# A change to a kernel

A Trainium2 kernel in raw Bass. Each change is traced through the code before it is run; then its result is given, and at the end why.

## The inputs

From the reference program:

~~~python
kernel_name = 'mk_early_fusion_d1_tok_img768_r4_ad33c6'
~~~

The reference program's inputs, by name, type and shape:

~~~text
x: float32 [4, 3, 64, 64]
txt: float32 [4, 128, 192]
L0_tok_W0: float32 [64, 48]
L0_tok_b0: float32 [64]
L0_tok_W1: float32 [64, 192]
L0_tok_b1: float32 [64]
L0_tok_W2: float32 [64, 768]
L0_tok_b2: float32 [64]
L0_tok_Wf: float32 [192, 192]
L0_tok_bf: float32 [192]
L0_tok_idx0: int32 [4096]
L0_tok_idx1: int32 [1024]
L0_tok_idx2: int32 [256]
L0_attn_in_proj_w: float32 [384, 192]
L0_attn_conv_w: float32 [192, 1, 4]
L0_attn_conv_b: float32 [192]
L0_attn_dt_w: float32 [192, 192]
L0_attn_dt_b: float32 [192]
L0_attn_B_w: float32 [16, 192]
L0_attn_C_w: float32 [16, 192]
L0_attn_A_log: float32 [192, 16]
L0_attn_D_param: float32 [192]
L0_attn_out_w: float32 [192, 192]
L0_attn_ln_g: float32 [192]
L0_attn_ln_b: float32 [192]
L0_ffn_Wr: float32 [8, 192]
L0_ffn_Wi: float32 [8, 768, 192]
L0_ffn_bi: float32 [8, 768]
L0_ffn_Wo: float32 [8, 192, 768]
L0_ffn_bo: float32 [8, 192]
~~~

## The kernel

This version passes the check below. Parts that the changes do not touch are left out, as marked.

~~~python
from contextlib import ExitStack
import concourse.bass as bass
import numpy as np
from concourse import mybir
F32 = mybir.dt.float32
BF16 = mybir.dt.bfloat16
I32 = mybir.dt.int32
U32 = mybir.dt.uint32
ALU = mybir.AluOpType
ACT = mybir.ActivationFunctionType
AX_X = mybir.AxisListType.X
P = 128
NB = 4
C = 192
CB = C - P
NJ = 3
L = NJ * P
NT = NJ * NB
EMB = 64
# ... lines 20 to 23 left out
S = 16
K = 4
U = 2 * L
E = 8
# ... lines 28 to 32 left out
W_E = W_DN + FC * C + 2
# ... lines 34 to 40 left out
TOPK = 2
NTOK = NB * L
NX = 4
MT = (TOPK * NTOK + E * (P - 1)) // P
# ... lines 45 to 47 left out
C_ID = 0
C_UP = C_ID + P
C_ROW = C_UP + P
# ... lines 51 to 55 left out
C_TOK = C_IOTA + P
C_PAD = C_TOK + TOPK * NT
C_EPS = C_PAD + 1
C_LOG = C_EPS + 1
N_CST = C_LOG + len(LOG1P_PAIRS)
H_W, H_CB, H_DTB, H_D, H_A = 0, 4, 5, 6, 7
N_CH = H_A + S
def constants():
    c = np.zeros((P, N_CST), np.float32)
    c[:, C_ID:C_ID + P] = np.eye(P)
    c[:, C_UP:C_UP + P] = np.triu(np.ones((P, P)), 1)
    for pair in range(2):
        for part in range(3):
            for s in range(S):
                c[64 * pair + S * part + s, C_ROW + S * pair + s] = 1
        c[64 * pair + S:64 * pair + 3 * S, C_NEG] = -1
        c[64 * pair + 2 * S:64 * pair + 3 * S, C_NEG + 1] = -1
    c[:, C_E8:C_E8 + E] = np.arange(E)
    c[:, C_M12:C_M12 + NT] = P * np.arange(NT)
    c[:, C_MASK:C_MASK + E * NT] = (np.arange(E * NT) % NT != 0)
    c[:, C_IOTA:C_IOTA + P] = np.arange(P)
# ... lines 77 to 83 stand in the diff
def interpolation(n_in, copies):
    pos = np.clip((np.arange(N_IMG) + 0.5) * (n_in / N_IMG) - 0.5, 0, n_in - 1)
    lo = np.floor(pos).astype(int)
    hi = np.minimum(lo + 1, n_in - 1)
    m = np.zeros((n_in, N_IMG), np.float32)
    m[lo, np.arange(N_IMG)] += 1 - (pos - lo)
    m[hi, np.arange(N_IMG)] += pos - lo
    out = np.zeros((copies, n_in, copies, N_IMG), np.float32)
    for k in range(copies):
        out[k, :, k] = m
    return out.reshape(copies * n_in, copies, N_IMG)
def build(nc, d, out):
    with ExitStack() as ctx:
        def sb(name, shape, dt=F32):
            return ctx.enter_context(nc.sbuf_tensor(name, shape, dt))
        def sem(name):
            return ctx.enter_context(nc.semaphore(name))
        cst = sb("cst", [P, N_CST])
        gidx = sb("gidx", [P, G0 + G1 + G2], I32)
# ... lines 103 to 113 left out
        bo = sb("bo", [P, C])
        w_all = sb("w_all", [P, E * W_E])
        h_tok = sb("h_tok", [P, NJ, NB, C])
        xn = sb("xn", [P, NJ, NB, C])
        x_cm = sb("x_cm", [P, 6 * (L + K - 1)])
        u_cm = sb("u_cm", [P, 6 * L])
        z_cm = sb("z_cm", [P, 6 * L])
        dt_cm = sb("dt_cm", [P, 6 * L])
        dtu_cm = sb("dtu_cm", [P, 6 * L])
# ... lines 123 to 129 left out
        b_parts = sb("b_parts", [P, 2, L], BF16)
        a_neg = sb("a_neg", [P, 2, S])
        ones_sq = sb("ones_sq", [P, P])
        stats = sb("stats", [P, NB, 6])
        mv = sb("mv", [P, 3, NT, 2])
        std = sb("std", [P, 3, NT])
        rstd = sb("rstd", [P, 3, NT])
        gate = sb("gate", [P, TOPK, NT])
        gtmp = sb("gtmp", [P, 2, NT])
        tiles = sb("tiles", [P, E])
        ends = sb("ends", [P, E])
        first = sb("first", [P, E])
        logit = sb("logit", [P, NT, E])
# ... lines 143 to 149 stand in the diff
        def early(parts, n):
            nonlocal taken
            taken += n
            assert taken <= (E - LATE) * W_E
            return w_all[0:parts, taken - n:taken]
        g0 = early(P, G0 * 12).rearrange("p (d r) -> p d r", d=G0)
        g1 = early(P, G1 * 48).rearrange("p (d r) -> p d r", d=G1)
        g2 = early(P, G2 * 192).rearrange("p (d r) -> p d r", d=G2)
        r0 = early(P, 384)
        r1 = early(P, 384)
        t0 = early(48, 1024)
        t1 = early(96, 512)
        t2 = early(48, 1024)
# ... lines 163 to 172 left out
        def scan_buffer(n):
# ... lines 174 to 176 left out
            return w_all[:, late - n:late]
# ... lines 178 to 191 left out
        def table(parts, *dims):
            nonlocal used
            size = int(np.prod(dims))
# ... lines 195 to 200 left out
        idf = table(P, NT, TOPK)
        pad_at = table(P, MT)
        hot = table(P, TOPK, NT, E)
# ... lines 204 to 207 left out
        pos_k = table(P, TOPK, NT, E)
        slot_f = table(P, TOPK * NT)
        slot_i = table(P, 3, TOPK * NT).bitcast(I32)
        digit = table(P, 2, TOPK * NT)
        tcmp = table(1, MT, E)
        tex = table(1, MT)
        xf = x_cm[:, 0:NT * C].rearrange("p (t c) -> p t c", t=NT)
        x_in = dt_cm[:, 0:NX * CW].rearrange("p (n c) -> p n c", n=NX)
        xe = u_cm[:, 512:1024].rearrange("p (n c) -> p n c", n=2)
        hid = [u_cm[:, 1024:1792], z_cm[:, 0:F]]
        y_out = u_cm[:, 1792:1792 + 2 * C].rearrange("p (n c) -> p n c", n=2)
        w_now = [x_cm[:, 0:W_E], y_cm[:, 0:W_E]]
        at_lo = [z_cm[:, 0:NT * P].rearrange("p (t s) -> p t s", t=NT),
                 dtu_cm[:, 0:NT * P].rearrange("p (t s) -> p t s", t=NT)]
        at_hi = dtu_cm[:, 1536:1536 + TOPK * NT * MT].rearrange("p (k t m) -> p k t m", k=TOPK, t=NT)
# ... lines 223 to 229 stand in the diff
        u3, z3, dt3, dtu3, y3 = (q3(t[:, 0:6 * L]) for t in (u_cm, z_cm, dt_cm, dtu_cm, y_cm))
# ... lines 231 to 237 stand in the diff
        ld_tok = sem("ld_tok")
        ld_in = sem("ld_in")
        ld_mix = sem("ld_mix")
        ld_exp = sem("ld_exp")
        gath12 = sem("gath12")
        gath0 = [sem("gath0_0"), sem("gath0_1")]
        dve_set = sem("dve_set")
        rearr = sem("rearr")
        coarse_ps = sem("coarse_ps")
        coarse_sb = sem("coarse_sb")
        patch_ps = sem("patch_ps")
        patch_sb = sem("patch_sb")
        fine_ps = sem("fine_ps")
# ... lines 251 to 303 left out
        route = sem("route")
        gate_e = sem("gate_e")
        cnt_ps = sem("cnt_ps")
        tok_ps = sem("tok_ps")
        gt_ps = sem("gt_ps")
        gt_rdy = sem("gt_rdy")
        bo_ps = sem("bo_ps")
        h_final = sem("h_final")
        x_sent = sem("x_sent")
        xin_l = [sem(f"xin_l{q}") for q in range(NX)]
        xe_ps = sem("xe_ps")
        xe_rdy = sem("xe_rdy")
        up_rdy = sem("up_weights")
        dn_rdy = sem("down_weights")
        up_ps = sem("up_ps")
        hid_rdy = sem("hid_rdy")
# ... lines 320 to 335 stand in the diff
            return (t3[:, 0:NB, lo:hi].rearrange("p (b k) n -> p b k n", b=2), t3[:, NB:6, lo:hi])
        def width(n):
            return RUNS[n][1] - RUNS[n][0]
        def chunk(t3, j):
            return t3[:, :, P * j:P * j + P]
        def dt_bank(n):
            w = width(n)
            return (ps[:, 4:6, 0:2 * w].rearrange("p b (k n) -> p b k n", k=2),
                    ps[:, 3 if n < 2 else 4, 0:2 * w].rearrange("p (k n) -> p k n", k=2))
        def xt_bank(n):
            return (7, 6) if n < 2 else (4, 5)
        def bc_bank(n):
            return ps[:, 2 if n < 2 else 5, 0:2 * width(n)]
# ... lines 349 to 364 left out
        def expert_loop(eng, step):
            for i in range(NX):
                step(i, i)
            with eng.Fori(1, (MT - 2) // NX) as m:
                for q in range(NX):
                    step(m * NX + q, q)
            for i in range(NX * ((MT - 2) // NX), MT):
                step(i, i % NX)
# ... lines 373 to 384 left out
        def _(sp):
            sp.dma_start(gidx[:, :], d["gidx"]).then_inc(ld_idx, 16)
            sp.dma_start(h_tok[:, 2, :, :], d["txt"].rearrange("b p c -> p b c")).then_inc(h_ready, 16)
            sp.dma_start(cst[:, :], d["cst"]).then_inc(ld_cst, 16)
            sp.dma_start(ip_a[:, :], d["ip_a"]).then_inc(ld_in, 16)
            for half in range(2):
                sp.dma_start(ip_b[CB * half:CB * half + CB, :], d["ip_b"]).then_inc(ld_in, 16)
            for dst, src in ((chan[:, :, :], d["chan"]), (w1T, d["w1T"]), (w2T, d["w2T"]), (w0T, d["w0T"]),
                             (b12[:, :], d["b12"]), (b0[:, :], d["b0"]), (wf_hi, d["wf_hi"]), (wf_lo, d["wf_lo"]),
                             (i12[0:64, :], d["i1"][0:64, 0:N_IMG]), (i12[64:80, :], d["i2"][0:16, 0:N_IMG])):
                sp.dma_start(dst, src).then_inc(ld_tok, 16)
            sp.dma_start(dw[:, :, :], d["dw"]).then_inc(ld_tok, 16)
            for dst, src in ((bc[:, :, 0:3 * S], d["bc"][:, :, 0, 0:3 * S]), (bc[:, :, 3 * S:4 * S], d["bc"][:, :, 1, 0:S]),
                             (ow[:, :, :], d["ow"]), (wr[:, :, :], d["wr"]), (bo[:, :], d["bo"])):
                sp.dma_start(dst, src).then_inc(ld_mix, 16)
            sp.dma_start(ln_gb[:, :, :], d["ln_gb"].to_broadcast([P, 2, C])).then_inc(ld_mix, 16)
            def store_c(n):
                sp.wait_ge(bc_copied, n + 1)
                lo, hi = RUNS[n]
                for j in range(lo // P, (hi - 1) // P + 1):
                    a, b = max(lo, P * j), min(hi, P * j + P)
                    for half in range(2):
                        sp.dma_start(c_dram.rearrange("(j s) (b t) -> j s b t", j=NJ, b=NB)
# ... lines 408 to 410 left out
            def broadcast_c(at):
                r = at % RING
                if at >= RING:
                    sp.wait_ge(hc_rdy, at - RING + 1)
                sp.dma_start(c_sb[r][:, 0:4 * P], c_dram[at:at + 1, :].to_broadcast([P, 4 * P])).then_inc(c_ready[r], 16)
                for half in range(2):
                    sp.dma_start(c_sb[r][64 * half:64 * half + 64, 4 * P:6 * P],
                                 c_dram[at:at + 1, 2 * P * half:2 * P * half + 2 * P].to_broadcast([64, 2 * P]))\
                        .then_inc(c_ready[r], 16)
            def load_expert(e, piece, pieces):
                w = W_E // pieces
                at = W_E * e + w * piece
                sp.dma_start(w_all[:, at:at + w], d["w_all"][:, at:at + w]).then_inc(ld_exp, 16)
            def send_rows(j):
                sp.wait_ge(xf_rdy, j + 1)
                for c0, c1, src in ((0, C, 0), (C, CW, P)):
                    sp.dma_start(x_dram.rearrange("(b j p) c -> j p b c", b=NB, j=NJ)[j, :, :, c0:c1],
# ... lines 428 to 430 left out
            sp.wait_ge(c_stored, 16 * 4)
# ... lines 432 to 434 left out
            for at in range(RING, STEPS):
                if at == S - 3:
                    store_c(2)
                if at == S:
                    sp.wait_ge(c_stored, 16 * 8)
                broadcast_c(at)
                if at > S and at % S == 13:
                    send_rows(at // S - 1)
                if at == S:
                    sp.wait_ge(xt_ready, 6)
                if at >= S and at % 2 and piece < PIECES * (E - LATE):
                    load_expert(piece // PIECES, piece % PIECES, PIECES)
                    piece += 1
            while piece < PIECES * (E - LATE):
                load_expert(piece // PIECES, piece % PIECES, PIECES)
                piece += 1
            sp.wait_ge(summed, STEPS)
            for e in range(E - LATE, E - 1):
                load_expert(e, 0, 1)
# ... lines 454 to 469 stand in the diff
            def gather(dst, table, col, signal):
                pool.indirect_dma_start(dst, None, d[table], bass.IndirectOffsetOnAxis(
                    ap=gidx[:, col:col + 1].bitcast(U32), axis=0)).then_inc(signal, 16)
            for n in range(G2):
                gather(g2[:, n, :], "pix2", G0 + G1 + n, gath12)
            for n in range(G1):
                gather(g1[:, n, :], "pix1", G0 + n, gath12)
            for n in range(G0):
                gather(g0[:, n, :], "pix0", n, gath0[n // GROUP])
            pool.wait_ge(ld_mix, 16 * N_MIX)
            def add_shift(n):
                pool.wait_ge(xn_ready, n + 1)
                nc.gpsimd.tensor_tensor(h_tok[:, JS[n], :, :], h_tok[:, JS[n], :, :],
                                        ln_gb[:, 1:2, :].to_broadcast([P, NB, C]), ALU.add).then_inc(hb_rdy, 1)
# ... lines 484 to 498 left out
            for k in range(TOPK):
                nc.gpsimd.tensor_tensor(what[:, k, :, 0, :], at_hi[:, k, :, :],
                                        cst[:, C_TOK + NT * k:C_TOK + NT * (k + 1)].rearrange("p (t o) -> p t o", o=1)
                                        .to_broadcast([P, NT, MT]), ALU.mult)
                nc.gpsimd.tensor_tensor(what[:, k, :, 1, :], at_hi[:, k, :, :],
                                        gate[:, k, :].rearrange("p (t o) -> p t o", o=1).to_broadcast([P, NT, MT]),
                                        ALU.mult).then_inc(whats, 1)
            pool.wait_ge(route, ROUTE_TOKENS)
            pool.wait_ge(x_sent, 16 * 2 * NJ)
            def fetch(i):
                pool.indirect_dma_start(x_in[:, i % NX, :], None, x_dram, bass.IndirectOffsetOnAxis(
                    ap=tok_in[:, i:i + 1].bitcast(U32), axis=0)).then_inc(xin_l[i % NX], 16)
            for i in range(NX):
                fetch(i)
            for i in range(MT):
                if i + NX < MT:
                    pool.wait_ge(xe_ps, i + 1)
                    fetch(i + NX)
# ... lines 517 to 531 stand in the diff
                pe.wait_ge(rearr, 1)
                for b in range(NB):
                    mm = nc.tensor.transpose(ps[0:96, 0, P * b:P * b + P], r1[:, 96 * b:96 * b + 96], ident)
                mm.then_inc(coarse_ps, 1)
                for n in range(G2):
                    for b in range(NB):
                        mm = nc.tensor.transpose(ps[0:48, 1 + n, P * b:P * b + P], g2[:, n, 48 * b:48 * b + 48], ident)
                mm.then_inc(coarse_ps, 1)
            def coarse_levels():
                pe.wait_ge(ld_tok, 16 * N_TOK)
                pe.wait_ge(coarse_sb, 3)
                for kh in range(2):
                    nc.tensor.matmul(ps[0:EMB, 0, 0:256], w1T[:, kh, :], t1[:, 256 * kh:256 * kh + 256],
                                     start=(kh == 0), stop=(kh == 1))
                for k in range(GROUP):
                    mm = nc.tensor.matmul(ps[EMB:2 * EMB, 1, 0:64], w2T[:, k, :], t2[:, 64 * k:64 * k + 64],
                                          start=(k == 0), stop=(k == GROUP - 1))
                mm.then_inc(coarse_ps, 1)
            def coarse_rows():
                pe.wait_ge(coarse_sb, 5)
                pe.wait_ge(z_ready, 1)
                for b in range(NB):
                    o = ps[:, 6 + b // 2, C * (b % 2):C * (b % 2) + C]
                    nc.tensor.matmul(o[0:64, :], y12t[0:64, 64 * b:64 * b + 64], wf_hi[0:64, :], start=True, stop=True)
                    mm = nc.tensor.matmul(o[64:80, :], y12t[64:128, 16 * b:16 * b + 16], wf_hi[64:128, :],
                                          start=True, stop=True)
                mm.then_inc(coarse_ps, 1)
            def patch_transposes(jt):
# ... lines 560 to 563 left out
                for b in range(NB):
                    mm = nc.tensor.transpose(ps[0:48, patch_bank(jt)[0], P * b:P * b + P],
                                             r0[:, 48 * (NB * jt + b):48 * (NB * jt + b) + 48], ident)
                mm.then_inc(patch_ps, 1)
# ... lines 568 to 583 left out
            def fused_tokens(jt):
                pe.wait_ge(fine_sb, jt + 1)
                for b in range(NB):
                    mm = nc.tensor.matmul(ps[:, patch_bank(jt)[2] + b // 2, C * (b % 2):C * (b % 2) + C],
                                          ycat_lo[:, P * b:P * b + P], wf_lo, start=False, stop=True, skip_group_check=True)
                mm.then_inc(fused_ps, 1)
            def norm_transposes(n):
# ... lines 591 to 598 left out
                for i in range(2):
                    for pair in range(2):
                        hb = CB * pair
                        mm = nc.tensor.matmul(ps[hb:hb + CB, b64, P * i:P * i + P], xn[:, j, 2 * pair + i, P:C], ident,
                                              start=True, stop=True)
                mm.then_inc(xt_ps, 1)
            def project(xz, bank, n):
# ... lines 606 to 619 left out
                for pair in range(2):
                    hb = CB * pair
                    mm = nc.tensor.matmul(out_high[pair], ip_b[hb:hb + CB, high], xt_b[hb:hb + CB, :],
                                          start=False, stop=True, skip_group_check=True)
                return mm
# ... lines 625 to 636 left out
            def dt_low(n):
# ... lines 638 to 641 left out
                for pair in range(2):
                    hb = 64 * pair
                    mm = nc.tensor.matmul(o[pair], dw[hb:hb + 64, 1, 0:P], u_rows(pair, n)[1],
                                          start=False, stop=True, skip_group_check=True)
                mm.then_inc(dt_ps, 1)
            def dt_high_and_bc(n):
# ... lines 648 to 659 left out
                for k in range(2):
                    for pair in range(2):
                        hb = 64 * pair
                        mm = nc.tensor.matmul(two(ps[hb:hb + 64, bank[k], 0:2 * width(n)]), w[k][1][hb:hb + 64],
                                              u_rows(pair, n)[1], start=False, stop=True, skip_group_check=True)
                    mm.then_inc(dt_ps if k == 0 else bc_ps, 1)
            def keep_warm(n, bank):
                for _ in range(n):
                    nc.tensor.matmul(ps[:, bank, 0:256], ident, cst[:, 0:256], start=True, stop=True)
            pe.wait_ge(ld_cst, 16)
            keep_warm(WARM["input weights"], 0)
# ... lines 671 to 675 left out
            keep_warm(WARM["coarse levels"], 4)
# ... lines 677 to 682 left out
            keep_warm(WARM["fine patches"], 0)
# ... lines 684 to 687 left out
            keep_warm(WARM["normed rows"], 0)
# ... lines 689 to 691 left out
            keep_warm(WARM["convolution"], 0)
# ... lines 693 to 734 left out
            def out_projection(j, i):
# ... lines 736 to 740 left out
                for b in (i, 2 + i):
                    hb = 64 * (b // 2)
                    mm = nc.tensor.matmul(attn_rows(b), y3[hb:hb + 64, 4 + i, P * j:P * j + P], ow[hb:hb + 64, 1, :],
                                          start=False, stop=True, skip_group_check=True)
                if i == 1:
                    mm.then_inc(attn_ps, 1)
            def router_transposes(j):
# ... lines 748 to 750 left out
                for i in range(2):
                    for pair in range(2):
                        hb = CB * pair
                        mm = nc.tensor.matmul(ps[hb:hb + CB, 5, P * i:P * i + P], xf[:, NB * j + 2 * pair + i, P:C], ident,
                                              start=True, stop=True)
                mm.then_inc(xft_ps, 1)
            def router_logits(j, i):
# ... lines 758 to 763 left out
                for pair in range(2):
                    hb = 64 * pair
                    mm = nc.tensor.matmul(o[pair], xft_b[hb:hb + 64, P * i:P * i + P], wr[hb:hb + 64, 1, :],
                                          start=False, stop=True)
                if i == 1:
                    mm.then_inc(logit_ps, 1)
            def filler():
                nc.tensor.matmul(ps[:, 7, 256:512], ident, cst[:, 0:256], start=False, stop=True, skip_group_check=True)
            pe.wait_ge(dve_set, 6)
            skip_term(0)
            for _ in range(WARM["first step"]):
# ... lines 775 to 812 left out
                    elif s not in (2, 4):
                        filler()
                if at >= 2 and (n == 0 or s != 2):
                    sum_states(at - 2)
            sum_states(STEPS - 2)
            residual_rows(2)
            sum_states(STEPS - 1)
            for i in range(2):
                out_projection(2, i)
            keep_warm(WARM["router's rows"], 0)
            router_transposes(2)
            for i in range(2):
                router_logits(2, i)
# ... lines 826 to 840 stand in the diff
                for t in range(NT):
                    mm = nc.tensor.matmul(ps[:, 7, 0:2 * MT], at_lo[k][:, t, :],
# ... lines 843 to 849 stand in the diff
                if is_at_least(i, 2):
                    pe.wait_ge(xe_rdy, i - 1)
                for c in range(2):
                    mm = nc.tensor.transpose(ps[:, p, P * c:P * c + P], x_in[:, q, P * c:P * c + P], ident)
                mm.then_inc(xe_ps, 1)
            def up(i, p):
                pe.wait_ge(xe_rdy, i + 1)
                pe.wait_ge(up_rdy, i + 1)
                if is_at_least(i, 2):
                    pe.wait_ge(hid_rdy, i - 1)
                w = w_now[p]
                for f in range(FC):
                    nc.tensor.matmul(ps[:, 2 + 2 * p + f // 3, P * (f % 3):P * (f % 3) + P],
                                     w[:, W_UA + P * f:W_UA + P * f + P], xe[:, p, 0:P],
                                     start=(f % 3 == 0), stop=False, skip_group_check=True)
                for f in range(FC // 2):
                    for half in range(2):
                        r = slice(CB * half, CB * half + CB)
                        mm = nc.tensor.matmul(ps[:, 2 + 2 * p + half, P * f:P * f + P],
                                              w[r, W_UB + P * f:W_UB + P * f + P], xe[r, p, P:2 * P],
                                              start=False, stop=True, skip_group_check=True)
                mm.then_inc(up_ps, 1)
            def down(i, p):
                pe.wait_ge(hid_rdy, i + 1)
                pe.wait_ge(dn_rdy, i + 1)
                if is_at_least(i, 2):
                    pe.wait_ge(y_rdy, i - 1)
                for f in range(FC):
                    mm = nc.tensor.matmul(ps[:, 6 + p, 0:C], hid[p][:, P * f:P * f + P],
                                          w_now[p][:, W_DN + C * f:W_DN + C * f + C], start=(f == 0), stop=(f == FC - 1))
                mm.then_inc(down_ps, 1)
            x_transposed(0, 0)
            x_transposed(1, 1)
            up(0, 0)
            def expert_tile(i, q):
                p = q % 2
                if is_below(i, MT - 2):
                    x_transposed(i + 2, (q + 2) % NX)
                if is_below(i, MT - 1):
# ... lines 889 to 907 stand in the diff
                act.wait_ge(gath12, 16 * (G2 + G1))
                nc.scalar.activation(r1.rearrange("p (b d c) -> p d b c", b=NB, d=G1),
                                     g1.rearrange("p d (b c) -> p d b c", b=NB), ACT.Copy).then_inc(rearr, 1)
            def load_table(func):
                nc.scalar.activation(warm_act[:, :], cst[:, C_EPS:C_EPS + 1], func)
            def coarse_transposed():
                act.wait_ge(coarse_ps, 1)
                nc.scalar.activation(t1.rearrange("p (k b t) -> p b k t", k=2, b=NB),
                                     ps[0:96, 0, :].rearrange("p (b k t) -> p b k t", b=NB, k=2), ACT.Copy)\
                    .then_inc(coarse_sb, 1)
                act.wait_ge(coarse_ps, 2)
                for n in range(G2):
                    nc.scalar.activation(t2[:, 512 * n:512 * n + 512].rearrange("p (k b t) -> p b k t", k=8, b=NB),
# ... lines 921 to 947 left out
            def fused_tokens(jt):
                act.wait_ge(fused_ps, jt + 1)
                o = patch_bank(jt)[2]
                nc.scalar.activation(h_tok[:, jt, :, :].rearrange("p (h b) c -> p h (b c)", h=2), ps[:, o:o + 2, 0:2 * C],
                                     ACT.Copy).then_inc(fused_sb, 1)
            def deviation(n):
# ... lines 954 to 956 left out
                nc.scalar.activation(std[:, norm, t], mv[:, norm, t, 1], ACT.Sqrt, bias=cst[:, C_EPS:C_EPS + 1])\
# ... lines 958 to 992 left out
            def squares_of(n, start=0, stop=len(LOG1P_PAIRS)):
# ... lines 994 to 996 left out
                for i in range(start, stop):
                    nc.scalar.activation(packed(squares[i], n, 6), dt3[:, :, RUNS[n][0]:RUNS[n][1]], ACT.Square,
                                         bias=cst[:, C_LOG + i:C_LOG + i + 1]).then_inc(square_rdy, 1)
# ... lines 1000 to 1018 left out
            for g in range(2):
                ins = nc.scalar.activation(diag[:, g, :], ident, ACT.Copy, scale=chan[:, g, H_D:H_D + 1])
            ins.then_inc(diag_rdy, 1)
# ... lines 1022 to 1120 left out
            nc.scalar.activation(gate_t, ps[:, 7, 0:NJ * P], ACT.Copy).then_inc(gt_rdy, 1)
            nc.scalar.activation(std[:, 0, 0:1], std[:, 0, 1:2], ACT.Gelu)
            def hidden(i, p):
# ... lines 1124 to 1126 left out
                for f in range(FC):
                    ins = nc.scalar.activation(hid[p][:, P * f:P * f + P],
                                               ps[:, 2 + 2 * p + f // 3, P * (f % 3):P * (f % 3) + P],
                                               ACT.Gelu, bias=w_now[p][:, W_BI + f:W_BI + f + 1])
                ins.then_inc(hid_rdy, 1)
            act.wait_ge(route, ROUTE_SCALES)
            hidden(0, 0)
            def expert_tile(i, q):
                p = q % 2
                if is_below(i, MT - 1):
                    hidden(i + 1, 1 - p)
                act.wait_ge(down_ps, i + 1)
                if is_at_least(i, 2):
                    act.wait_ge(y_sent, 16 * (i - 1))
                nc.scalar.activation(y_out[:, p, :], ps[:, 6 + p, 0:C], ACT.Copy,
                                     scale=gate_s[:, bass.ds(i, 1)]).then_inc(y_rdy, 1)
            expert_loop(act, expert_tile)
        @block.vector
        def _(dve):
# ... lines 1146 to 1149 left out
            def scan_constants():
                rows = cst[:, C_ROW:C_ROW + 2 * S].rearrange("p (u s) -> p u s", u=2)
                v.tensor_copy(pick[:, 0:2, :, :].rearrange("p u s c -> p (u s) c"),
                              cst[:, C_ROW:C_ROW + 2 * S].rearrange("p (n o) -> p n o", o=1)
                              .to_broadcast([P, 2 * S, P])).then_inc(dve_set, 1)
                for half in range(2):
                    v.tensor_copy(pick[:, 2, :, 64 * half:64 * half + 64],
                                  rows[:, half, :].rearrange("p (s o) -> p s o", o=1).to_broadcast([P, S, 64]))\
                        .then_inc(dve_set, 1)
                v.memset(ones_sq[:, :], 1.0).then_inc(dve_set, 1)
                for r in range(RING):
                    ins = v.memset(segments(decay[:, r, :])[:, :, 0:2], 0.0)
                ins.then_inc(dve_set, 1)
            groups = 0
            inverses = 0
            def means(src):
                nonlocal groups
                norm, j = NORMS[groups]
                for b in range(NB):
                    ins = v.bn_stats(stats[:, b, :], src[b])
                ins.then_inc(ln_step, 1)
                groups += 1
                dve.wait_ge(ln_step, groups)
                for b in range(NB):
                    ins = v.bn_aggr(mv[:, norm, NB * j + b, :], stats[:, b, :])
                ins.then_inc(mean_rdy, 1)
# ... lines 1176 to 1186 left out
            def input_means(n):
# ... lines 1188 to 1191 left out
                means([h_tok[:, JS[n], b, :] for b in range(NB)])
            def input_norm(n):
                j = JS[n]
                inverse()
                for b in range(NB):
                    ins = normalise(0, xn[:, j, b, :], h_tok[:, j, b, :], NB * j + b)
                ins.then_inc(xn_ready, 1)
            def linear(n):
                for g in range(2):
                    dve.wait_ge(abs_rdy, 2 * n + g + 1)
                    v.tensor_scalar(run_of(dtu3, n)[g], dt_bank(n)[g], chan[:, g, H_DTB:H_DTB + 1], 0.0,
                                    ALU.add, ALU.max).then_inc(linear_rdy, 1)
            def convolution(n):
                dve.wait_ge(x_out, n + 1)
                lo, hi = RUNS[n]
                for g, q in ((0, slice(0, NB)), (1, slice(NB, 6))):
# ... lines 1208 to 1211 left out
                    for k in range(K - 1):
                        dve.wait_ge(conv_step, at + k + 1)
                        v.scalar_tensor_tensor(y, x3[:, q, lo + k:hi + k], chan[:, g, H_W + k:H_W + k + 1], y,
                                               ALU.mult, ALU.add).then_inc(conv_step, 1)
            def split(n):
                lo, hi = RUNS[n]
                part = b_parts[:, :, lo:hi]
                rows, low = packed(bc_rows, n, 2), packed(rest, n, 2)
                dve.wait_ge(bc_copied, n + 1)
                v.tensor_copy(part, rows).then_inc(split_step, 1)
                dve.wait_ge(split_step, 5 * n + 1)
                v.scalar_tensor_tensor(low, part, cst[:, C_NEG:C_NEG + 1], rows, ALU.mult, ALU.add).then_inc(split_step, 1)
# ... lines 1224 to 1226 left out
                v.scalar_tensor_tensor(low, part, cst[:, C_NEG + 1:C_NEG + 2], low, ALU.mult, ALU.add)\
# ... lines 1228 to 1230 left out
            def softplus(n):
                lo, hi = RUNS[n]
                e, poly, dtu = dt3[:, :, lo:hi], y3[:, :, lo:hi], dtu3[:, :, lo:hi]
                for i, (_, b) in enumerate(LOG1P_PAIRS):
# ... lines 1235 to 1237 left out
                    v.scalar_tensor_tensor(poly, packed(squares[i], n, 6), b, e if i == 0 else poly,
                                           ALU.add, ALU.mult).then_inc(log_step, 1)
                dve.wait_ge(log_step, 4 * n + 4)
                dve.wait_ge(linear_rdy, 2 * n + 2)
                v.scalar_tensor_tensor(e, poly, LOG1P_SCALE, dtu, ALU.mult, ALU.add).then_inc(dt_rdy, 1)
# ... lines 1243 to 1260 left out
            for p in range(2):
                ins = v.memset(segments(wide(p))[:, :, 0:2], 0.0)
            ins.then_inc(lead_set, 1)
            softplus(1)
            def state_step(at):
# ... lines 1266 to 1276 left out
                v.tensor_tensor_scan(states[p], decay[:, at % RING, :], wide(p), 0.0, ALU.mult, ALU.add).then_inc(scanned, 1)
# ... lines 1278 to 1280 left out
            def residual(j):
# ... lines 1282 to 1284 left out
                for b in range(NB):
                    t = NB * j + b
                    ins = v.scalar_tensor_tensor(rr[:, b, :], both[b], mv[:, 1, t, 0:1], ln_gb[:, 0, :],
                                                 ALU.subtract, ALU.mult)
                ins.then_inc(rr_rdy, 1)
                dve.wait_ge(rr_rdy, j + 1)
            def new_h(j):
                inverse()
                for b in range(NB):
                    t = NB * j + b
                    ins = v.scalar_tensor_tensor(h_tok[:, j, b, :], rr[:, b, :], rstd[:, 1, t:t + 1], h_tok[:, j, b, :],
                                                 ALU.mult, ALU.add)
                ins.then_inc(h_new, 1)
                dve.wait_ge(h_new, j + 1)
                means([h_tok[:, j, b, :] for b in range(NB)])
            def router_rows(j):
                inverse()
                for b in range(NB):
                    ins = normalise(2, xf[:, NB * j + b, :], h_tok[:, j, b, :], NB * j + b)
                ins.then_inc(xf_rdy, 1)
            def largest(j):
                dve.wait_ge(logit_rdy, j + 1)
                for t in range(NB * j, NB * j + NB):
                    ins = v.max(top_v[:, t, :], logit[:, t, :])
                ins.then_inc(top_step, 1)
                dve.wait_ge(top_step, 2 * j + 1)
                for t in range(NB * j, NB * j + NB):
                    ins = v.max_index(top_i[:, t, :], top_v[:, t, :], logit[:, t, :])
                ins.then_inc(top_step, 1)
            for at in range(STEPS):
# ... lines 1315 to 1327 left out
                else:
# ... lines 1329 to 1332 left out
                    elif s == 8:
                        if n == 1:
                            dve.wait_ge(hb_rdy, NJ)
# ... lines 1336 to 1346 left out
            dve.wait_ge(top_step, 2 * NJ)
            at_r = 0
            def rt(ins):
                nonlocal at_r
                at_r += 1
                ins.then_inc(route, 1)
                dve.wait_ge(route, at_r)
            rt(v.tensor_copy(idf[:, :, :], top_i[:, :, 0:TOPK]))
            e8 = cst[:, C_E8:C_E8 + E].rearrange("p (o e) -> p o e", o=1).to_broadcast([P, NT, E])
            for k in range(TOPK):
                ins = v.tensor_tensor(hot[:, k, :, :], idf[:, :, k:k + 1].to_broadcast([P, NT, E]), e8, ALU.is_equal)
            rt(ins)
            rt(v.tensor_tensor(cnt[:, :, :].rearrange("p e t -> p t e"), hot[:, 0, :, :], hot[:, 1, :, :], ALU.add))
            rt(v.tensor_tensor(gtmp[:, 0, :], top_v[:, :, 1], top_v[:, :, 0], ALU.subtract))
            assert at_r == ROUTE_EXP
            dve.wait_ge(gate_e, 1)
            rt(v.tensor_scalar(gtmp[:, 1, :], gtmp[:, 0, :], 1.0, None, ALU.add))
            rt(v.reciprocal(gate[:, 0, :], gtmp[:, 1, :]))
            rt(v.tensor_tensor(gate[:, 1, :], gtmp[:, 0, :], gate[:, 0, :], ALU.mult))
            for k in range(TOPK):
                ins = v.tensor_tensor(pos_k[:, k, :, :], hot[:, k, :, :],
                                      gate[:, k, :].rearrange("p (t o) -> p t o", o=1).to_broadcast([P, NT, E]), ALU.mult)
            rt(ins)
            dve.wait_ge(dve_set, 8)
            rt(v.tensor_tensor(gate_e8[:, :, 0:E], pos_k[:, 0, :, :], pos_k[:, 1, :, :], ALU.add))
            assert at_r == ROUTE_GATE, at_r
            dve.wait_ge(cnt_ps, 1)
            tot = ps[:, 6, 0:E * NT]
            runf = run[:, :, :].rearrange("p e t -> p (e t)")
            rt(v.tensor_tensor_scan(runf, cst[:, C_MASK:C_MASK + E * NT], tot, 0.0, ALU.mult, ALU.add))
            m12 = cst[:, C_M12:C_M12 + NT].rearrange("p (o m) -> p o m", o=1).to_broadcast([P, E, NT])
            rt(v.tensor_tensor(cmp12[:, :, :], run[:, :, NT - 1:NT].to_broadcast([P, E, NT]), m12, ALU.is_gt))
            rt(v.tensor_reduce(tiles[:, :], cmp12[:, :, :], AX_X, ALU.add))
# ... lines 1380 to 1386 stand in the diff
            for k in range(TOPK):
                ins = v.tensor_tensor(pos_k[:, k, :, :], hot[:, k, :, :], pos[:, :, :], ALU.mult)
            rt(ins)
            rt(v.tensor_reduce(slot_f, pos_k[:, :, :, :].rearrange("p k t e -> p (k t) e"), AX_X, ALU.add))
            rt(v.tensor_copy(slot_i[:, 0, :], slot_f))
            rt(v.tensor_scalar(slot_i[:, 1, :], slot_i[:, 0, :], 7, None, ALU.logical_shift_right))
            rt(v.tensor_scalar(slot_i[:, 2, :], slot_i[:, 0, :], P - 1, None, ALU.bitwise_and))
            rt(v.tensor_copy(digit[:, :, :], slot_i[:, 1:3, :]))
            dig = digit[:, :, :].rearrange("p d (k t o) -> p d k t o", k=TOPK, o=1)
            iota_m = cst[:, C_IOTA:C_IOTA + MT].rearrange("p (o m) -> p o m", o=1).to_broadcast([P, NT, MT])
            iota_p = cst[:, C_IOTA:C_IOTA + P].rearrange("p (o m) -> p o m", o=1).to_broadcast([P, NT, P])
            for k in range(TOPK):
                ins = v.tensor_tensor(at_hi[:, k, :, :], dig[:, 0, k, :, :].to_broadcast([P, NT, MT]), iota_m, ALU.is_equal)
            rt(ins)
            assert at_r == ROUTE_HI, at_r
            for k in range(TOPK):
                rt(v.tensor_tensor(at_lo[k], dig[:, 1, k, :, :].to_broadcast([P, NT, P]), iota_p, ALU.is_equal))
            t31 = cst[0:P, C_IOTA:C_IOTA + MT].rearrange("p (m o) -> p m o", o=1)[0:1].to_broadcast([1, MT, E])
            rt(v.tensor_tensor(tcmp[:, :, :], ends[0:1, :].rearrange("p (o e) -> p o e", o=1).to_broadcast([1, MT, E]),
                               t31, ALU.is_le))
# ... lines 1407 to 1417 stand in the diff
                e = dve.value_load(texi[0:1, bass.ds(i, 1)], min_val=0, max_val=E - 1)
                if is_at_least(i, 2):
                    dve.wait_ge(hid_rdy, i - 1)
                v.tensor_copy(w_now[p][:, 0:W_DN], w_all[:, bass.ds(e * W_E, W_DN)]).then_inc(up_rdy, 1)
                return e
            def down_weights(i, p, e):
                if is_at_least(i, 2):
                    dve.wait_ge(down_ps, i - 1)
                v.tensor_copy(w_now[p][:, W_DN:W_E], w_all[:, bass.ds(e * W_E + W_DN, W_E - W_DN)]).then_inc(dn_rdy, 1)
            def tokens(i, p):
                dve.wait_ge(xe_ps, i + 1)
                if is_at_least(i, 2):
                    dve.wait_ge(up_ps, i - 1)
                v.tensor_copy(xe[:, p, :], ps[:, p, 0:2 * P]).then_inc(xe_rdy, 1)
            dve.wait_ge(ld_exp, 16 * (PIECES * (E - LATE) + LATE))
            dve.wait_ge(x_sent, 16 * 2 * NJ)
            e = up_weights(0, 0)
            tokens(0, 0)
            down_weights(0, 0, e)
            def expert_tile(i, q):
                p = q % 2
                if is_below(i, MT - 1):
                    tokens(i + 1, 1 - p)
# ... lines 1441 to 1463 stand in the diff
    from concourse import mybir as _mybir
    from concourse.bass_utils import run_bass_kernel_spmd as _run
    a = {n: _np.asarray(v) for n, v in x.items()}
    cat = _np.concatenate
    def patches(p):
        h = 64 // p
        t = a["x"].reshape(4, 3, h, p, h, p).transpose(2, 4, 0, 3, 5, 1)
        return t.reshape(h * h, 4 * p * p * 3)
    def chunks(w):
        return _np.stack([w[0:128], cat([w[128:192], w[128:192]])], axis=1)
    def parts(w):
        return cat([w.T, w.T, w.T, _np.zeros_like(w.T)], axis=1)
# ... lines 1476 to 1478 left out
    d = {
        "pix0": patches(1), "pix1": patches(2), "pix2": patches(4),
        "gidx": cat([a[T + "idx0"].reshape(2, 128, 16).transpose(1, 0, 2).reshape(128, 32),
                     a[T + "idx1"].reshape(64, 2, 8).transpose(1, 0, 2).reshape(128, 8),
                     a[T + "idx2"].reshape(16, 2, 8).transpose(2, 0, 1).reshape(128, 2)], axis=1),
        "txt": a["txt"], "cst": constants(),
# ... lines 1485 to 1489 left out
        "chan": chunks(cat([a[A + "conv_w"].reshape(192, 4), a[A + "conv_b"][:, None], a[A + "dt_b"][:, None],
                            a[A + "D_param"][:, None], a[A + "A_log"]], axis=1)),
        "ip_a": a[A + "in_proj_w"].T[0:128], "ip_b": a[A + "in_proj_w"].T[128:192],
        "dw": chunks(a[A + "dt_w"].T),
        "bc": chunks(_np.stack([parts(a[A + "B_w"]), parts(a[A + "C_w"])], axis=1)),
        "ow": chunks(a[A + "out_w"].T), "wr": chunks(a[M + "Wr"].T),
        "ln_gb": _np.stack([a[A + "ln_g"], a[A + "ln_b"]])[None],
        "w_all": cat([
# ... lines 1498 to 1501 left out
            _np.zeros((128, 8, 2), _np.float32)], axis=2).reshape(128, -1),
        "bo": cat([cat([a[M + "bo"], _np.zeros((24, 192), _np.float32)])] * 4),
# ... lines 1504 to 1506 left out
    for name, v in d.items():
        v = _np.ascontiguousarray(v)
        arrays["in_" + name] = v
        args[name] = nc.dram_tensor("in_" + name, v.shape, _mybir.dt.from_np(v.dtype), kind="ExternalInput").ap()
    out = nc.dram_tensor("out_0", (4, 384, 192), F32, kind="ExternalOutput").ap()
# ... lines 1512 to 1514 left out
~~~

## The check

Each version is built for the chip and then run in the instruction-level simulator with its race detector on. The run must end, and the outputs must be finite and agree with the reference within bounds. A version can fail by a data race, a semaphore race, a deadlock, NaN or inf, wrong values, a read of memory that it has not written, or a refusal by the build. The simulator fills memory that was never written with NaN and refuses most reads of bytes that still belong to an earlier tile. The race detector takes semaphore waits and drains, with what follows from them, as order. Queue order serves between TensorE's matmuls and transposes, except in the row-tile case below; on another engine it does not order a compute instruction's write after an earlier compute instruction's read, whatever the distance. It also counts as data races, when nothing orders them, two engines on one PSUM bank and 32-partition quadrant, reads included; two matmuls from different row tiles of one tiling mode into one bank and quadrant; and two Pool instructions in which different Q7 cores both read or both write the same 16 partitions, the cores being counted from each operand's start partition. A wait on an engine's compute instruction covers its earlier compute instructions. Most reads of SBUF or PSUM bytes last written under another tensor's name are refused, padding included.

## Change 1, to the kernel above

~~~diff
--- before.py
+++ after.py
@@ -77,7 +77,7 @@
     j, b = np.divmod(np.arange(NT), NB)
     for k in range(TOPK):
         c[:, C_TOK + NT * k:C_TOK + NT * (k + 1)] = TOPK * (np.arange(P)[:, None] + L * b + P * j) + k + 1
-    c[:, C_PAD] = TOPK * NTOK + np.arange(P) + 1
+    c[:, C_PAD] = TOPK * (NTOK + np.arange(P)) + 1
     c[:, C_EPS] = EPS
     c[:, C_LOG:] = [a for a, _ in LOG1P_PAIRS]
     return c
@@ -143,7 +143,7 @@
         top_v = sb("top_v", [P, NT, 8])
         top_i = sb("top_i", [P, NT, 8], U32)
         tok_in = sb("tok_in", [P, MT], I32)
-        tok_out = sb("tok_out", [P, MT], I32)
+        tok_row = sb("tok_row", [P, MT], I32)
         gate_s = sb("gate_s", [P, MT])
         texi = sb("texi", [1, MT], I32)
         taken = 0
@@ -223,7 +223,6 @@
         what = u_cm[:, 0:TOPK * NT * 2 * MT].rearrange("p (k t w m) -> p k t w m", k=TOPK, t=NT, w=2)
         gate_e8 = z_cm[:, 1536:1920].rearrange("p (t e) -> p t e", t=NT)
         gate_t = z_cm[:, 1920:2304]
-        y_two = w_all[:, 0:NT * TOPK * C].rearrange("p (t k c) -> p t k c", t=NT, k=TOPK)
         ps = ctx.enter_context(nc.psum_tensor("ps", [P, 8, 512], F32))
         def q3(t):
             return t.rearrange("p (q n) -> p q n", q=6)
@@ -231,7 +230,7 @@
         x3 = q3(x_cm[:, :])
         ident = cst[:, C_ID:C_ID + P]
         x_dram = nc.dram_tensor("x_dram", [NTOK, CW], F32, kind="Internal").ap()
-        y_dram = nc.dram_tensor("y_dram", [TOPK * NTOK + P, C], F32, kind="Internal").ap()
+        sum_dram = nc.dram_tensor("sum_dram", [NTOK + P, C], F32, kind="Internal").ap()
         c_dram = nc.dram_tensor("c_dram", [NJ * S, NB * P], F32, kind="Internal").ap()
         ld_idx = sem("ld_idx")
         ld_cst = sem("ld_cst")
@@ -320,16 +319,14 @@
         down_ps = sem("down_ps")
         y_rdy = sem("y_rdy")
         y_sent = sem("y_sent")
-        y_back = [sem(f"y_back{j}") for j in range(NJ)]
-        summed_up = sem("summed_up")
-        summed_pool = sem("summed_pool")
+        sum_set = sem("sum_set")
         out_st = sem("out_st")
         N_TOK, N_IN, N_MIX = 11, 3, 6
         JS = [2, 0, 1]
         RUNS = [(2 * P + K - 1, L), (0, P), (P, 2 * P + K - 1)]
         NORMS = [(0, 2), (0, 0), (0, 1), (1, 0), (2, 0), (1, 1), (2, 1), (1, 2), (2, 2)]
         WARM = {"input weights": 10, "coarse levels": 2, "fine patches": 16, "normed rows": 8, "convolution": 8,
-                "first step": 12, "router's rows": 14, "counts": 6, "slots": 10, "first tile": 6}
+                "first step": 12, "router's rows": 14, "counts": 6, "slots": 4, "first tile": 6}
         STEPS = NJ * S
         def run_of(t3, n):
             lo, hi = RUNS[n]
@@ -454,16 +451,14 @@
             send_rows(2)
             sp.wait_ge(logit_ps, NJ)
             load_expert(E - 1, 0, 1)
+            sp.wait_ge(h_final, 1)
+            for j in range(NJ):
+                sp.dma_start(sum_dram[0:NTOK, :].rearrange("(b j p) c -> j p b c", b=NB, j=NJ)[j], h_tok[:, j, :, :])\
+                    .then_inc(sum_set, 16)
             sp.wait_ge(y_sent, 16 * MT)
-            y_rows = y_dram[0:TOPK * NTOK, :].rearrange("(b j p k) c -> j p b (k c)", b=NB, j=NJ, k=TOPK)
-            for j in range(NJ):
-                sp.dma_start(y_two[:, NB * j:NB * j + NB, :, :].rearrange("p b k c -> p b (k c)"), y_rows[j])\
-                    .then_inc(y_back[j], 16)
-            for j in range(NJ):
-                sp.wait_ge(summed_up, TOPK * (j + 1))
-                sp.wait_ge(summed_pool, TOPK * (j + 1))
-                sp.dma_start(out.rearrange("b (j p) c -> j p b c", j=NJ)[j], h_tok[:, j, :, :]).then_inc(out_st, 16)
-            sp.wait_ge(out_st, 16 * NJ)
+            for b in range(NB):
+                sp.dma_start(out[b], sum_dram[L * b:L * b + L, :]).then_inc(out_st, 16)
+            sp.wait_ge(out_st, 16 * NB)
         @block.gpsimd
         def _(pool):
             pool.wait_ge(ld_idx, 16)
@@ -517,15 +512,11 @@
                 pool.wait_ge(y_rdy, i + 1)
                 if i:
                     pool.wait_ge(y_sent, 16 * i)
-                pool.indirect_dma_start(y_dram, bass.IndirectOffsetOnAxis(
-                    ap=tok_out[:, i:i + 1].bitcast(U32), axis=0), y_out[:, i % 2, :], None).then_inc(y_sent, 16)
-            pool.wait_ge(h_final, 1)
-            for j in range(NJ):
-                pool.wait_ge(y_back[j], 16)
-                for k in range(TOPK):
-                    nc.gpsimd.tensor_tensor(h_tok[:, j, NB - 1, :], h_tok[:, j, NB - 1, :],
-                                            y_two[:, NB * j + NB - 1, k, :], ALU.add).then_inc(summed_pool, 1)
-                    pool.wait_ge(summed_pool, TOPK * j + k + 1)
+                else:
+                    pool.wait_ge(sum_set, 16 * NJ)
+                pool.indirect_dma_start(sum_dram, bass.IndirectOffsetOnAxis(
+                    ap=tok_row[:, i:i + 1].bitcast(U32), axis=0), y_out[:, i % 2, :], None,
+                    compute_op=ALU.add).then_inc(y_sent, 16)
         @block.tensor
         def _(pe):
             def coarse_transposes():
@@ -826,15 +817,26 @@
             keep_warm(WARM["counts"], 0)
             pe.wait_ge(route, ROUTE_CNT)
             cv = cnt[:, :, :].rearrange("p e t -> p (e t)")
-            nc.tensor.matmul(ps[:, 1, 0:E * NT], cst[:, C_UP:C_UP + P], cv, start=True, stop=True)
+            nc.tensor.matmul(ps[:, 6, 128:128 + E * NT], cst[:, C_UP:C_UP + P], cv, start=True, stop=True)
             nc.tensor.matmul(ps[:, 6, 0:E * NT], ones_sq[:, :], cv, start=True, stop=True).then_inc(cnt_ps, 1)
             pe.wait_ge(route, ROUTE_GATE)
             for j in range(NJ):
                 mm = nc.tensor.transpose(ps[:, 7, P * j:P * j + P],
                                          gate_e8[:, NB * j:NB * j + NB, :].rearrange("p t e -> p (t e)"), ident)
             mm.then_inc(gt_ps, 1)
-            keep_warm(WARM["slots"], 0)
             pe.wait_ge(gt_rdy, 1)
+            for b in range(NB):
+                for j in range(2):
+                    mm = nc.tensor.matmul(ps[:, b, 256 * j:256 * j + C], gate_t[32 * b:32 * b + E, P * j:P * j + P],
+                                          bo[32 * b:32 * b + E, :], start=True, stop=True)
+            mm.then_inc(bo_ps, 1)
+            for b in range(NB):
+                if b >= 2:
+                    pe.wait_ge(bo_ps, b)
+                nc.tensor.matmul(ps[:, 4 + b % 2, 256 * (b // 2):256 * (b // 2) + C],
+                                 gate_t[32 * b:32 * b + E, 2 * P:3 * P], bo[32 * b:32 * b + E, :],
+                                 start=True, stop=True).then_inc(bo_ps, 1)
+            keep_warm(WARM["slots"], 7)
             for k in range(TOPK):
                 pe.wait_ge(route, ROUTE_LO + k)
                 pe.wait_ge(whats, k + 1)
@@ -843,7 +845,8 @@
                                           what[:, k, t, :, :].rearrange("p w m -> p (w m)"),
                                           start=(k == 0 and t == 0), stop=(k == TOPK - 1 and t == NT - 1))
             mm.then_inc(tok_ps, 1)
-            keep_warm(WARM["first tile"], 2)
+            keep_warm(WARM["first tile"], 7)
+            pe.wait_ge(h_final, 1)
             def x_transposed(i, q):
                 p = q % 2
                 pe.wait_ge(xin_l[q], 16 * (i // NX + 1) if isinstance(i, int) else (i - q) * (16 // NX) + 16)
@@ -889,19 +892,6 @@
                     up(i + 1, 1 - p)
                 down(i, p)
             expert_loop(pe, expert_tile)
-            pe.wait_ge(xe_rdy, MT)
-            pe.wait_ge(hid_rdy, MT)
-            for b in range(NB):
-                for j in range(2):
-                    mm = nc.tensor.matmul(ps[:, b, 256 * j:256 * j + C], gate_t[32 * b:32 * b + E, P * j:P * j + P],
-                                          bo[32 * b:32 * b + E, :], start=True, stop=True)
-            mm.then_inc(bo_ps, 1)
-            for b in range(NB):
-                if b >= 2:
-                    pe.wait_ge(bo_ps, b)
-                nc.tensor.matmul(ps[:, 4 + b % 2, 256 * (b // 2):256 * (b // 2) + C],
-                                 gate_t[32 * b:32 * b + E, 2 * P:3 * P], bo[32 * b:32 * b + E, :],
-                                 start=True, stop=True).then_inc(bo_ps, 1)
         @block.scalar
         def _(act):
             def coarse_order():
@@ -1380,7 +1370,7 @@
             rt(v.tensor_tensor_scan(ends[:, :], ones_sq[:, 0:E], tiles[:, :], 0.0, ALU.mult, ALU.add))
             rt(v.tensor_tensor(first[:, :], ends[:, :], tiles[:, :], ALU.subtract))
             rt(v.tensor_tensor(runf, runf, tot, ALU.subtract))
-            rt(v.tensor_tensor(runf, runf, ps[:, 1, 0:E * NT], ALU.add))
+            rt(v.tensor_tensor(runf, runf, ps[:, 6, 128:128 + E * NT], ALU.add))
             rt(v.scalar_tensor_tensor(pos[:, :, :].rearrange("p t e -> p e t"),
                                       first[:, :].rearrange("p (e o) -> p e o", o=1).to_broadcast([P, E, NT]),
                                       float(P), run[:, :, :], ALU.mult, ALU.add))
@@ -1407,11 +1397,20 @@
             rt(v.tensor_reduce(tex[:, :], tcmp[:, :, :], AX_X, ALU.add))
             rt(v.tensor_scalar(tex[:, :], tex[:, :], float(E - 1), None, ALU.min))
             rt(v.tensor_copy(texi[:, :], tex[:, :]))
+            dve.wait_ge(bo_ps, 1)
+            for b in range(NB):
+                v.tensor_tensor(h_tok[:, 0:2, b, :], h_tok[:, 0:2, b, :],
+                                ps[:, b, :].rearrange("p (j c) -> p j c", j=2)[:, :, 0:C], ALU.add)
+            dve.wait_ge(bo_ps, 1 + NB)
+            for h in range(2):
+                ins = v.tensor_tensor(h_tok[:, 2, 2 * h:2 * h + 2, :], h_tok[:, 2, 2 * h:2 * h + 2, :],
+                                      ps[:, 4:6, 256 * h:256 * h + C], ALU.add)
+            ins.then_inc(h_final, 1)
             dve.wait_ge(tok_ps, 1)
             rt(v.tensor_scalar(pad_at, ps[:, 7, 0:MT], 0.0, cst[:, C_PAD:C_PAD + 1], ALU.is_equal, ALU.mult))
-            rt(v.scalar_tensor_tensor(tok_out[:, :], ps[:, 7, 0:MT], -1.0, pad_at, ALU.add, ALU.add))
-            rt(v.tensor_scalar(tok_in[:, :], tok_out[:, :], 1, None, ALU.logical_shift_right))
-            rt(v.tensor_scalar(tok_in[:, :], tok_in[:, :], NTOK - 1, None, ALU.min))
+            rt(v.scalar_tensor_tensor(tok_row[:, :], ps[:, 7, 0:MT], -1.0, pad_at, ALU.add, ALU.add))
+            rt(v.tensor_scalar(tok_row[:, :], tok_row[:, :], 1, None, ALU.logical_shift_right))
+            rt(v.tensor_scalar(tok_in[:, :], tok_row[:, :], NTOK - 1, None, ALU.min))
             rt(v.tensor_copy(gate_s[:, :], ps[:, 7, MT:2 * MT]))
             assert at_r == ROUTE_SCALES, at_r
             def up_weights(i, p):
@@ -1441,23 +1440,6 @@
                     e = up_weights(i + 1, 1 - p)
                     down_weights(i + 1, 1 - p, e)
             expert_loop(dve, expert_tile)
-            dve.wait_ge(bo_ps, 1)
-            for b in range(NB):
-                v.tensor_tensor(h_tok[:, 0:2, b, :], h_tok[:, 0:2, b, :],
-                                ps[:, b, :].rearrange("p (j c) -> p j c", j=2)[:, :, 0:C], ALU.add)
-            dve.wait_ge(bo_ps, 1 + NB)
-            for h in range(2):
-                ins = v.tensor_tensor(h_tok[:, 2, 2 * h:2 * h + 2, :], h_tok[:, 2, 2 * h:2 * h + 2, :],
-                                      ps[:, 4:6, 256 * h:256 * h + C], ALU.add)
-            ins.then_inc(h_final, 1)
-            dve.wait_ge(h_final, 1)
-            for j in range(NJ):
-                dve.wait_ge(y_back[j], 16)
-                for k in range(TOPK):
-                    v.tensor_tensor(h_tok[:, j, 0:NB - 1, :], h_tok[:, j, 0:NB - 1, :],
-                                    y_two[:, NB * j:NB * j + NB - 1, k, :],
-                                    ALU.add).then_inc(summed_up, 1)
-                    dve.wait_ge(summed_up, TOPK * j + k + 1)
 def kernel(**x):
     import numpy as _np
     import concourse.bacc as _bacc
~~~

### Trace

1. Hunks, in the diff's order.
- `c[:, C_PAD]` becomes `TOPK * (NTOK + p) + 1`.
- `tok_out` is renamed `tok_row`, same [P, MT] I32.
- `y_two` (a view of `w_all`) goes.
- `y_dram` becomes `sum_dram`, [NTOK + P, C].
- Semaphores `y_back`, `summed_up`, `summed_pool` go; `sum_set` comes. `WARM["slots"]` drops from 10 to 4.
- SP: three stores of `h_tok` into `sum_dram` after `h_final`, then four DRAM-to-DRAM copies to `out`.
- Pool: the scatter becomes an accumulate into `sum_dram`, first waiting on `sum_set`; the Pool additions go.
- PE: the `C_UP` count matmul moves from bank 1 to bank 6 columns 128 on; the `bo` matmuls move before the slots (banks 0 to 5); both warm-up runs move to bank 7; `pe.wait_ge(h_final, 1)` is added.
- The tail of PE loses the `bo` block with waits on `xe_rdy` and `hid_rdy`.
- DVE: reads of bank 6 columns 128 on; the `bo` additions move before `tok_ps`; `tok_row` takes the shift; the tail goes.

2. Indices. NT = 12, NTOK = 4·384 = 1536, MT = (3072 + 8·127)//128 = 4088//128 = 31. A used slot carries `TOPK*row + k + 1`; minus 1 and shifted right by 1 gives row. An empty slot carries 0, so `pad_at` adds 2·(1536 + p) + 1, minus 1, shifted: 1536 + p. The largest is 1663, and `sum_dram` has 1664 rows. `tok_in` is clamped to 1535. In bounds.

3. Does the accumulate repeat an index inside one DMA? The Trainium skill's DMA page requires unique destination indices in one DMA. One tile holds one expert's slots, and a token's two picks are different experts; the pad rows differ by p. Unique. Between DMAs, `pool.wait_ge(y_sent, 16 * i)` orders tile i after tile i−1 in full, and i = 0 waits `sum_set` at 48, which is all three stores. Accumulation issued from GpSimd is the legal side. Closed.

4. Who writes rows 1536 to 1663 before the first accumulate? The printed stores fill `sum_dram[0:NTOK, :]` only. An accumulate reads its destination, and 31·128 = 3968 slots against 3072 used leaves 896 empty slots always. So pad rows of unwritten DRAM are read and added to. The output copies take rows `L*b` to `L*b + L`, at most 1535, so that content does not reach `out`. This is a real candidate for a read of unwritten memory or NaN on the way; it happens at the scatter, late in the run.

5. Count matmuls in bank 6: E·NT = 96, so columns 128 to 223 and 0 to 95 are disjoint. Both start with `start=True`; the second clears bits but not data, and neither accumulates. `cnt_ps` sits on the second, and covers the first. DVE reads one PSUM operand at a time. PE next writes bank 6 only in `down`, after `h_final`, which follows the DVE reads. Closed.

6. `bo` matmuls early. Row tiles start at 32b; the first group uses bank b, so different row tiles have different banks. In the second group, b = 0 and 1 use banks 4 and 5, giving `bo_ps` = 2 and 3; b = 2 waits 2 before reusing bank 4, b = 3 waits 3 before bank 5. Could older readers still be in banks 0 to 5? `pe.wait_ge(gt_rdy, 1)` covers earlier ACT work and `ROUTE_GATE` covers earlier DVE work; DVE after that reads only bank 6 until `bo_ps`. DVE waits `bo_ps` 1 and then 5. Closed.

7. Can the new `h_final` wait cycle? DVE needs `bo_ps`, which needs `gt_rdy`, which needs `ROUTE_GATE`; none needs `h_final`. The `tok_ps` matmuls come before PE's `h_final` wait, and DVE signals `h_final` before waiting `tok_ps`. No cycle. PE's `x_transposed` writes to banks 0 and 1 come after `h_final`, so after the `bo` reads.

8. `keep_warm(WARM["slots"], 7)`: bank 7 was last read by ACT in `gate_t, ps[:, 7, 0:NJ * P]`, whose `gt_rdy` PE has waited for. The token matmuls after it are TensorE instructions of the same full array and open with `start=True`. Closed.

9. `keep_warm(WARM["first tile"], 7)`: is it ordered against DVE's reads of the tokens? PE's lines run: the last token matmul into `ps[:, 7, 0:2 * MT]`, `mm.then_inc(tok_ps, 1)`, then six matmuls into `ps[:, bank, 0:256]` with bank = 7. `keep_warm` has no wait. The next wait, `pe.wait_ge(h_final, 1)`, comes after them. DVE runs `dve.wait_ge(tok_ps, 1)` and then reads `ps[:, 7, 0:MT]` twice and `ps[:, 7, MT:2 * MT]` once. Columns 0 to 61 lie inside 0 to 255. The increment belongs to the matmul before the six, so the DVE wait says nothing about them; and PE waits for none of the reads, since `h_final` is signalled before them.

10. So the warm-up writes and the DVE reads touch the same bytes of bank 7, all four quadrants, unordered. The Trainium skill's PSUM page says a TensorE write against a VectorE read of one bank and quadrant needs a semaphore guard and is a collision otherwise. If the writes land first, the identity and the triangle replace the token numbers, and the values are wrong too. The old line used bank 2, away from the reads.

11. Remaining places. `rt` counts: five before and five after in the scales part, so `ROUTE_SCALES` agrees. `h_tok` additions follow `new_h` and the `rt` waits; SP stores after `h_final`. `out[b]` rows b·384 + j·128 + p match the store's layout, and SP waits `y_sent` at 16·31. Closed.

12. Ranking. The bank 7 race is certain on every schedule, because no wait joins the two sides, and it comes before the scatter that reads unwritten pad rows. Wrong values would be a consequence of it. The forecast is a data race between the last warm-up matmuls and DVE's token reads, with the unwritten pad rows as the second fault.

Verdict before the run: it fails with a data race (chance of passing: 3 in 100).

### Result

The version failed with a data race.

~~~text
PsumBankConflict: PSUM bank conflict (core 0): DVE READ(ps) and the earlier PE WRITE(ps) both use PSUM bank 7, partitions 0-31, and nothing orders them: the earlier instruction is PE instruction #689 and engine DVE is only synchronized with PE instructions through #683.
Prior Instruction I-1822 :  PE Matmult out=[dt.float32@ps_set+3584:[[4096, 128], [1, 256]]] in=[dt.float32@cst_set:[[564, 128], [1, 256]], dt.float32@cst_set:[[564, 128], [1, 128]]] start_tensor_calc=True stop_tensor_calc=True tile_size=(128, 128) tile_position=(0, 0) 
Current Instruction I-3490 : DVE TensorScalarPtr wait:S[tok_ps]>=1 out=[dt.float32@decay_set+24:[[2340, 128], [1, 31]]] in=[dt.float32@ps_set+3584:[[4096, 128], [1, 31]], 0, dt.float32@cst_set+558:[[564, 128], [1, 1]]] op0=AluOpType.is_equal reverse0=False op1=AluOpType.mult reverse1=False apply_transpose=False is_tensor_scalar_addr=False is_scalar_tensor_tensor=False is_tensor_tensor_scan=False negate_second_output=False  update:S[route]++1
~~~

## Trying a fix

Steps 9 and 10 found it: PE instruction #689 is the last of the six `WARM["first tile"]` matmuls into bank 7, while `tok_ps` covers PE only through #683, before DVE's `is_equal` read. Step 4's unwritten pad rows 1536 to 1663 of `sum_dram` also need a store that the first scatter awaits.

~~~diff
--- before.py
+++ after.py
@@ -453,4 +453,5 @@
             load_expert(E - 1, 0, 1)
             sp.wait_ge(h_final, 1)
+            sp.dma_start(sum_dram[NTOK:NTOK + P, :], h_tok[:, 0, 0, :]).then_inc(sum_set, 16)
             for j in range(NJ):
                 sp.dma_start(sum_dram[0:NTOK, :].rearrange("(b j p) c -> j p b c", b=NB, j=NJ)[j], h_tok[:, j, :, :])\
@@ -514,5 +515,5 @@
                     pool.wait_ge(y_sent, 16 * i)
                 else:
-                    pool.wait_ge(sum_set, 16 * NJ)
+                    pool.wait_ge(sum_set, 16 * (NJ + 1))
                 pool.indirect_dma_start(sum_dram, bass.IndirectOffsetOnAxis(
                     ap=tok_row[:, i:i + 1].bitcast(U32), axis=0), y_out[:, i % 2, :], None,
@@ -846,5 +847,5 @@
                                           start=(k == 0 and t == 0), stop=(k == TOPK - 1 and t == NT - 1))
             mm.then_inc(tok_ps, 1)
-            keep_warm(WARM["first tile"], 7)
+            keep_warm(WARM["first tile"], 6)
             pe.wait_ge(h_final, 1)
             def x_transposed(i, q):
~~~

DVE's bank 6 reads precede the `ROUTE_LO` steps that PE awaits, and `down` writes that bank only later, so the warm-up has it alone. The extra store gives all 128 pad rows finite values, and the four stores make 64, which Pool now awaits. Those rows never reach `out`. What remains is a hidden fault in the accumulating scatter, or in left-out lines that touch banks 0 to 5 around the early `bo` matmuls. Chance of passing: 85 in 100.

The patched version passed the check.

The run confirms that `keep_warm(WARM["first tile"], 6)` removes the conflict; the patch cures it, and the warm-up still runs before the `h_final` wait. The patched version was not run on a chip. The try's statement that the pad rows "also need a store" is not proven: no message named them. It makes the first scatter wait for a fourth store, of rows that never reach `out`.

## Why change 1 failed

The deciding rule is that two engines on one PSUM bank and quadrant need an order between them; it is in the check's text and on the Trainium skill's PSUM page. Before the change the same call used bank 2, which DVE's token reads do not touch.

A chip can be harmed (not run). That page gives `PSUM_COLLISION` and wrong read data when the accesses coincide. A warm-up write landing first also replaces token numbers and gates.

The trace in hindsight. The forecast of a data race was right, and by the right cause: steps 9 and 10 decided it. Step 10 has a false detail, "the identity and the triangle replace the token numbers": DVE reads columns 0 to 61, and the warm-up writes the identity to 0 to 127 and the triangle to 128 to 255, so only the identity does. Step 12's "the unwritten pad rows as the second fault" is not borne out: no message named those rows, and the patched version stores them, so its pass does not show that the check would have refused them. Step 4's point that the rows do not reach `out` holds.

To carry over. When warm-up matmuls move to another PSUM bank, check which other engine may still read or write that bank, and what orders it against them: an increment on an earlier matmul does not cover the warm-up matmuls issued after it.
